# A change to a kernel

A Trainium2 kernel in raw Bass. Each change is traced through the code before it is run; then its result is given, and at the end why.

## The inputs

The reference program's inputs, by name, type and shape:

~~~text
x: float32 [32, 32, 512]
ctx_768: float32 [32, 257, 384]
mask_BxS_bk0: bool [32, 32]
L0_xattn_Wq: float32 [512, 512]
L0_xattn_Wkv: float32 [1024, 384]
L0_attn_Wq: float32 [512, 1024]
L0_attn_bq: float32 [1024]
L0_attn_Wk: float32 [512, 1024]
L0_attn_bk: float32 [1024]
L0_attn_Wv: float32 [512, 1024]
L0_attn_bv: float32 [1024]
L0_attn_Wb: float32 [512, 16]
L0_attn_bb: float32 [16]
L0_attn_Wfd: float32 [512, 16]
L0_attn_bfd: float32 [16]
L0_attn_fast_decay_bias: float32 [16]
L0_attn_Wsd: float32 [512, 16]
L0_attn_bsd: float32 [16]
L0_attn_slow_decay_bias: float32 [16]
L0_attn_Wfg: float32 [512, 16]
L0_attn_bfg: float32 [16]
L0_attn_Wsg: float32 [512, 16]
L0_attn_bsg: float32 [16]
L0_attn_Wg: float32 [512, 1024]
L0_attn_bg: float32 [1024]
L0_attn_onorm_w: float32 [64]
L0_attn_Wo: float32 [1024, 512]
L0_attn_bo: float32 [512]
L0_attn_resonance_flux: float32 []
L0_ffn_router_w: float32 [512, 8]
L0_ffn_gate_proj: float32 [8, 512, 1408]
L0_ffn_up_proj: float32 [8, 512, 1408]
L0_ffn_down_proj: float32 [8, 1408, 512]
~~~

## The kernel

This version passes the check below. Parts that the changes do not touch are left out, as marked.

~~~python
from contextlib import ExitStack, contextmanager
import concourse.bass as bass
from concourse import mybir
F32 = mybir.dt.float32
F32R = mybir.dt.float32r
U8 = mybir.dt.uint8
I32 = mybir.dt.int32
ALU = mybir.AluOpType
ACT = mybir.ActivationFunctionType
AX = mybir.AxisListType
P = 128
B, N, C = 32, 32, 512
TOK = B * N
NT = TOK // P
BT = P // N
KC = C // P
M, CY = 257, 384
KY = CY // P
HX, DX = 16, 32
HG = P // DX
H, DK = 16, 64
HC = H * DK // P
HALF = TOK // 2
TH = HALF // P
SG = B * H // P
BS = P // H
W = 8
NZ = 10
# ... lines 29 to 31 left out
E, F = 8, 1408
# ... lines 33 to 37 left out
NG = 5
EPS = 1e-5
# ... lines 40 to 42 left out
    def sem(name):
        made.append(nc.alloc_semaphore(name))
        return made[-1]
# ... lines 46 to 50 left out
        self.eng, self.sem, self.n, self.base = eng, sem, 0, 0
# ... lines 52 to 55 left out
def layer_norm(nc, tag, x_nat, xnT, ident, psum, row_scale=None, residual_T=None, before=None, after=None, xn=None):
    with ExitStack() as ctx:
        sb = lambda name, shape: ctx.enter_context(nc.sbuf_tensor(tag + name, shape, F32))
        sem = lambda name: ctx.enter_context(nc.semaphore(tag + name))
# ... lines 60 to 65 left out
        with nc.Block() as block:
# ... lines 67 to 106 left out
            def _(pe):
# ... lines 108 to 117 left out
                for t in range(NT):
# ... lines 119 to 121 left out
                    for k in range(KC):
                        mm = pe.transpose(psum[t % 2][:, k * P:(k + 1) * P], xn[:, t, k * P:(k + 1) * P], ident[:, :])
# ... lines 124 to 127 left out
def cross_attention(nc, d, ps, ident, x_nat, xnT, mask_scale):
    with ExitStack() as ctx:
        sb = lambda name, shape: ctx.enter_context(nc.sbuf_tensor(name, shape, F32))
        sem = lambda name: ctx.enter_context(nc.semaphore(name))
# ... lines 132 to 137 left out
        oT = sb("oT", [P, KC, TOK])
        mask_u8 = ctx.enter_context(nc.sbuf_tensor("mask_u8", [P, NT], U8))
        x_in, w_in, consts, vl_done, vl_copied, vl_out = (sem("x_in"), sem("xw_in"), sem("consts"), sem("vl_done"),
# ... lines 141 to 150 left out
        def constants(pool):
            ones = nc.gpsimd.memset(ident[:, :], 0.0)
# ... lines 153 to 166 left out
        def last_values(pe):
            pe.wait_ge(w_in, 48)
            pe.wait_ge(consts, 2)
            for k in range(KY):
                mm = pe.matmul(ps[7][0:B, :], ctx_last[:, k, :], wkv[:, k, C:2 * C], start=(k == 0), stop=(k == KY - 1))
# ... lines 172 to 175 left out
        with nc.Block() as block:
            @block.tensor
            def _(pe):
                for i in range(2 * KC):
                    c, hf = i % KC, i // KC
                    if i >= 4:
                        pe.wait_ge(q_copied, i - 3)
                    for k in range(KC):
                        mm = pe.matmul(ps[i % 4], wq[:, k, c * P:(c + 1) * P], xnT[:, k, hf * HALF:(hf + 1) * HALF],
# ... lines 185 to 187 left out
            def _(dve):
                for i in range(2 * KC):
                    c, hf = i % KC, i // KC
# ... lines 191 to 194 left out
def attend(nc, d, ps, ident, wkv, block_mask, qT, oT, vl_out):
    with ExitStack() as ctx:
        sb = lambda name, shape: ctx.enter_context(nc.sbuf_tensor(name, shape, F32))
        sem = ctx.enter_context(cleared_semaphores(nc))
# ... lines 199 to 212 left out
        t_done, t_copied, o_done, o_taken, qb_done = sem("t_done"), sem("t_copied"), sem("o_done"), sem("o_taken"), sem("qb_done")
# ... lines 214 to 221 left out
        with nc.Block() as block:
# ... lines 223 to 236 left out
            def _(pe):
                def keys_values(b, s, r):
                    pe.wait_ge(ctx_in[s], (r + 1) * 32)
                    for c in range(KC):
                        if not first(b):
                            pe.wait_ge(exp_done, (b - 1) * KC + c + 1)
                        for k in range(KY):
                            mm = pe.matmul(ps[c][:, 0:M], wkv[:, k, c * P:(c + 1) * P], ctxT[s][:, k, :],
# ... lines 245 to 248 left out
                    for m in range(2):
                        for k in range(KY):
                            mm = pe.matmul(ps[4 + m], ctxT[s][:, k, m * P:(m + 1) * P], wkv[:, k, C:2 * C],
# ... lines 252 to 259 left out
                def apply(b, s, values_ahead):
                    pe.wait_ge(norm_done, b + 1)
                    for m in range(3):
                        if m > 0 and values_ahead:
                            pe.wait_ge(v_copied, (b + 1) * 2 + m)
                        rows = P if m < 2 else 1
                        bank = [6, 4, 5][m]
                        for c in range(KC):
                            mm = pe.transpose(ps[bank][0:rows, c * P:(c + 1) * P], prob[s][:, c, m * P:m * P + rows],
# ... lines 269 to 273 left out
                    for c in range(KC):
# ... lines 275 to 277 left out
                        mm = pe.matmul(ps[7][:, cols], v_tail[s][:, cols], probT_tail[s][:, cols], start=False, stop=True)
# ... lines 279 to 352 left out
def project(nc, d, ps, ident, xnT, v_nat):
    with ExitStack() as ctx:
        sb = lambda name, shape: ctx.enter_context(nc.sbuf_tensor(name, shape, F32))
        sem = lambda name: ctx.enter_context(nc.semaphore(name))
        w = [sb(f"pw{n}", [P, KC, H * DK]) for n in "kqv"]
        bias = sb("p_bias", [P, 3, HC])
# ... lines 359 to 367 left out
        w_in = [sem(f"pw_in{n}") for n in "kqvg"]
        zeroed, consts, bias_done = sem("g_zeroed"), sem("p_consts"), sem("g_bias_done")
# ... lines 370 to 375 left out
        PJ_BANK = [0, 1, 7]
        with nc.Block() as block:
            @block.sync
            def _(sp):
# ... lines 380 to 388 left out
                sp.dma_start(g_bias2[H:2 * H, :], d["fast_decay_bias"]).then_inc(w_in[3], 16)
                sp.dma_start(g_bias2[2 * H:3 * H, :], d["slow_decay_bias"]).then_inc(w_in[3], 16)
                sp.dma_start(w[2][:, :, :], d["Wv"].rearrange("(k p) n -> p k n", p=P)).then_inc(w_in[2], 16)
# ... lines 392 to 398 left out
                sp.dma_start(d["gates"][0:NG * H, :], gates[:, :]).then_inc(gates_out, 16)
                sp.dma_start(d["gates"][NG * H:(NG + 1) * H, :], qq[:, :]).then_inc(gates_out, 16)
# ... lines 401 to 404 left out
            def _(pool):
                nc.gpsimd.memset(g_bias2[:, :], 0.0).then_inc(zeroed, 1)
                nc.gpsimd.memset(head_cols[:, :, :], 0.0).then_inc(consts, 1)
                pool.wait_ge(consts, 1)
                for c in range(HC):
                    for a in range(2):
                        nc.gpsimd.memset(head_cols[a * DK:(a + 1) * DK, c, 2 * c + a:2 * c + a + 1], 1.0).then_inc(consts, 1)
# ... lines 412 to 414 left out
            def _(pe):
                for hf in range(2):
                    cols = slice(hf * HALF, (hf + 1) * HALF)
                    n = hf * JOBS
                    for part in (0, 1, 3, 2):
                        if hf == 0:
                            pe.wait_ge(w_in[part], [64, 16, 16, 16 * (2 * NG + 2)][part])
                        for c in range(HC if part < 3 else 1):
                            if n >= 3:
                                pe.wait_ge(pj_used, n - 2)
                            for k in range(KC):
                                if part < 3:
                                    mm = pe.matmul(ps[PJ_BANK[n % 3]], w[part][:, k, c * P:(c + 1) * P], xnT[:, k, cols],
                                                   start=(k == 0), stop=(k == KC - 1))
                                else:
                                    mm = pe.matmul(ps[PJ_BANK[n % 3]][0:NG * H, :], w_gates[:, k, :], xnT[:, k, cols],
                                                   start=(k == 0), stop=(k == KC - 1))
                            mm.then_inc(pj_done, 1)
                            n += 1
                    pe.wait_ge(consts, 1 + 2 * HC)
                    if hf:
                        pe.wait_ge(qq_used, hf)
                    for c in range(HC):
                        pe.wait_ge(sq_done, hf * HC + c + 1)
                        pe.matmul(ps[6][0:H, :], head_cols[:, c, :], q_sq[c % 2][:, :],
                                  start=(c == 0), stop=(c == HC - 1)).then_inc(qq_mm, 1)
                    pe.wait_ge(pj_used, (hf + 1) * JOBS)
                    for t in range(hf * TH, (hf + 1) * TH):
                        tc = tile_cols(t)
                        for j in range(PAIRS):
# ... lines 445 to 449 left out
                            if j < 4:
                                for i in range(2):
                                    for a in range(2):
                                        rows = slice(a * DK, (a + 1) * DK)
                                        mm = pe.matmul(bank[a][:, i * 2 * P:(i + 1) * 2 * P], kqT[rows, 2 * j + i, 0, tc],
                                                       kqT[rows, 2 * j + i, :, tc], start=True, stop=True)
                            elif j < 6:
                                for i in range(4):
                                    for a in range(2):
                                        rows, c = slice(a * DK, (a + 1) * DK), (j - 4) * 4 + i
                                        mm = pe.matmul(bank[a][:, i * P:(i + 1) * P], vT[rows, c, tc], vT[rows, c, tc],
                                                       start=True, stop=True)
                            else:
                                for c in range(HC):
                                    mm = pe.transpose(bank[c // 4][:, (c % 4) * P:(c % 4 + 1) * P], vT[:, c, tc], ident[:, :])
                            mm.then_inc(pair_done, 1)
            def take_pair(eng, copy, a, t, j):
# ... lines 467 to 472 left out
                if j == 6:
                    copy(v_nat[:, t, a * 512:(a + 1) * 512], bank).then_inc(used, 1)
                    return
                for b in range(BT):
                    rows = slice(b * N, (b + 1) * N)
# ... lines 478 to 486 left out
            def _(dve):
                dve.wait_ge(w_in[3], 16 * (2 * NG + 2))
                nc.vector.tensor_tensor(g_bias[:, :], g_bias[:, :], g_bias2[:, :], ALU.add).then_inc(bias_done, 1)
                for hf in range(2):
                    for c in range(HC):
                        dve.wait_ge(pj_used, hf * JOBS + HC + c + 1)
                        if hf * HC + c >= 2:
                            dve.wait_ge(qq_mm, hf * HC + c - 1)
                        nc.vector.tensor_tensor(q_sq[c % 2][:, :], kqT[:, c, 1, :], kqT[:, c, 1, :], ALU.mult).then_inc(sq_done, 1)
                    dve.wait_ge(qq_mm, (hf + 1) * HC)
                    nc.vector.tensor_copy(qq[:, hf * HALF:(hf + 1) * HALF], ps[6][0:H, :]).then_inc(qq_used, 1)
# ... lines 498 to 501 left out
            def _(act):
                for hf in range(2):
                    cols = slice(hf * HALF, (hf + 1) * HALF)
                    if hf:
                        act.wait_ge(pair_done, hf * TH * PAIRS)
                    n = hf * JOBS
                    for part in (0, 1, 3, 2):
                        for c in range(HC if part < 3 else 1):
                            act.wait_ge(pj_done, n + 1)
                            if part == 3:
                                act.wait_ge(bias_done, 1)
                                nc.scalar.activation(gates[:, cols], ps[PJ_BANK[n % 3]][0:NG * H, :], ACT.Sigmoid,
                                                     bias=g_bias[:, 0:1]).then_inc(pj_used, 1)
                            else:
                                dst = vT[:, c, :] if part == 2 else kqT[:, c, part, :]
                                nc.scalar.activation(dst, ps[PJ_BANK[n % 3]], ACT.Silu,
                                                     bias=bias[:, part, c:c + 1]).then_inc(pj_used, 1)
# ... lines 519 to 522 left out
def recurrence(nc, d):
    with ExitStack() as ctx:
        sb = lambda name, shape: ctx.enter_context(nc.sbuf_tensor(name, shape, F32))
        sem = lambda name: ctx.enter_context(nc.semaphore(name))
# ... lines 527 to 529 left out
        outw = sb("r_outw", [P, SG, N, N])
        prod, q_prod = sb("r_prod", [P, PROD]), sb("r_qprod", [P, SG * N * N // 4])
        rkq, inv = sb("r_rkq", [P, SG, 2, N]), sb("r_inv", [P, SG, 2, N])
        bk2, rho, kap, tmp = sb("r_bk2", [P, SG, N]), sb("r_rho", [P, SG, N]), sb("r_kap", [P, SG, N]), sb("r_tmp", [P, SG, N])
        cf = prod[:, 0:SG * N * NZ].rearrange("p (s t k) -> p s t k", s=SG, t=N)
        mix, wz = sb("r_mix", [P, 3, NZ]), sb("r_wz", [P, SG, N, 3, NZ])
# ... lines 536 to 554 left out
        with nc.Block() as block:
            @block.sync
            def _(sp):
                sp.dma_start(rf[:, :], d["rf"].to_broadcast([P, 1])).then_inc(loaded, 16)
                for s in range(SG):
                    for i in range(BS):
                        b = s * BS + i
                        rows = slice(i * H, (i + 1) * H)
                        sp.dma_start(G[rows, s, :, :, :].rearrange("h i e n -> h i (e n)"),
                                     d["gram"][b * N:(b + 1) * N, :].rearrange("i (h e) -> h i e", h=H)).then_inc(loaded, 16)
                        sp.dma_start(gt[rows, s, :, :],
                                     d["gates"].rearrange("(g h) t -> h g t", h=H)[:, :, b * N:(b + 1) * N]).then_inc(loaded, 16)
                sp.wait_ge(zeroed, 3)
                sp.dma_start(d["x_slots"].rearrange("(s p) c -> p s c", p=P),
                             blank[:, None, :].to_broadcast([P, TILES, C])).then_inc(blank_out, 16)
                sp.wait_ge(blank_out, 16)
                sp.wait_ge(out_done, N * POOL_STEPS)
                for s in range(SG):
                    sp.dma_start(d["outw"][s * P:(s + 1) * P, :], outw[:, s, :, :].rearrange("p j t -> p (j t)")).then_inc(stored, 16)
                sp.wait_ge(stored, 16 * SG)
            @block.gpsimd
            def _(pool):
# ... lines 577 to 584 left out
                nc.gpsimd.memset(outw[:, :, :, :], 0.0).then_inc(zeroed, 1)
# ... lines 586 to 588 left out
                for i in range(N - 1, 0, -1):
                    n = N - i
                    part = q_prod[:, 0:SG * i * n].rearrange("p (s j t) -> p s j t", s=SG, j=i)
# ... lines 592 to 596 left out
                for t in range(N):
# ... lines 598 to 605 left out
                    nc.gpsimd.tensor_tensor(outsum[:, :, 0:m], outs[:, 0, :, 0:m], outs[:, 1, :, 0:m], ALU.add).then_inc(out_done, 1)
                    pool.wait_ge(out_done, n + 3)
                    nc.gpsimd.tensor_tensor(outw[:, :, 0:m, t], outsum[:, :, 0:m], G[:, :, 0:m, 1, t], ALU.mult).then_inc(out_done, 1)
            @block.scalar
            def _(act):
                act.wait_ge(sq_ready, 1)
                nc.scalar.activation(inv[:, :, :, :], rkq[:, :, :, :], ACT.Sqrt).then_inc(sq_done, 1)
                for t in range(N):
                    act.wait_ge(nm_ready, t + 1)
                    nc.scalar.activation(root[:, :, :], nm[:, :, :], ACT.Sqrt).then_inc(root_ready, 1)
            @block.vector
            def _(dve):
# ... lines 618 to 624 left out
                ts(rkq[:, :, 0, :], diag(0), 1e-6, None, ALU.add)
                ts(rkq[:, :, 1, :], gt[:, :, NG, :], 1e-6, None, ALU.add).then_inc(sq_ready, 1)
                rf1 = rf[:, 0:1]
                ts(mix[:, 0, 6:7], rf1, 0.0, 1.0, ALU.mult, ALU.add)
                ts(mix[:, 2, 8:9], rf1, 0.0, 1.0, ALU.mult, ALU.add)
                ts(mix[:, 0, 7:8], rf1, 2.0, None, ALU.mult)
                ts(mix[:, 2, 7:8], rf1, 2.0, None, ALU.mult)
                ts(mix[:, 1, 6:7], rf1, 1.0, None, ALU.mult)
                ts(mix[:, 1, 8:9], rf1, 1.0, None, ALU.mult)
                tt(mix[:, 0, 8:9], rf1, rf1, ALU.mult)
                tt(mix[:, 2, 6:7], rf1, rf1, ALU.mult)
                link(ts(mix[:, 1, 7:8], rf1, rf1, 1.0, ALU.mult, ALU.add))
                red(mix[:, :, 9:10], mix[:, :, 6:9], AX.X, ALU.add)
                ts(mix[:, :, 2:6:3], mix[:, :, 6:9:2], 2.0, None, ALU.mult)
                nc.vector.tensor_copy(mix[:, :, 3], mix[:, :, 7])
                nc.vector.tensor_copy(mix[:, :, 4], mix[:, :, 7])
                link(stt(mix[:, :, 0], mix[:, :, 6], 2.0, mix[:, :, 7], ALU.mult, ALU.add))
                link(stt(mix[:, :, 1], mix[:, :, 8], 2.0, mix[:, :, 7], ALU.mult, ALU.add))
                ts(mix[:, :, 0:6], mix[:, :, 0:6], CAP_SCALE, None, ALU.mult)
                link(ts(mix[:, :, 9:10], mix[:, :, 9:10], CAP_SCALE, None, ALU.mult))
                dve.wait_ge(sq_done, 1)
                link(nc.vector.reciprocal(rkq[:, :, :, :], inv[:, :, :, :]))
# ... lines 647 to 657 left out
                link(stt(tmp[:, :, :], beta, -2.0, kap[:, :, :], ALU.mult, ALU.add))
# ... lines 659 to 661 left out
                for x in range(6, 9):
                    ts(cf[:, :, :, x], beta, 0.0, 1.0, ALU.mult, ALU.add)
# ... lines 664 to 670 left out
                for s in range(SG):
                    ins = tt(wz[:, s, :, :, :], bc(cf[:, s, :, None, :], [N, 3, NZ]), bc(mix[:, None, :, :], [N, 3, NZ]), ALU.mult)
                link(ins)
                dve.wait_ge(bk_ready, 1)
                for i in range(N - 2, 0, -1):
                    n = N - 1 - i
                    part = prod[:, 0:SG * i * n].rearrange("p (s j t) -> p s j t", s=SG, j=i)
                    link(tt(part, bc(bk[:, :, i, 0:i][:, :, :, None], [SG, i, n]),
                            bc(G[:, :, i, 0, i + 1:N][:, :, None, :], [SG, i, n]), ALU.mult))
                    link(tt(G[:, :, 0:i, 0, i + 1:N], G[:, :, 0:i, 0, i + 1:N], part, ALU.subtract))
                dve.wait_ge(zeroed, 2)
                for t in range(N):
                    u, m = t % PSI, t + 1
                    if t:
                        link(tt(pr[:, :, :, 0:t], phi[:, :, :, 0:t], bc(G[:, None, :, 0:t, 0, t], [2, SG, t]), ALU.mult))
                        rows = [(x, min(x + W, m), min(x + W, t)) for x in range(0, m, W)]
                        parts, at = [], 0
                        for lo, hi, cols in rows:
# ... lines 689 to 691 left out
                        for (lo, hi, cols), part in zip(rows, parts):
                            for a in range(2):
                                ins = tt(part[:, a], G[:, :, lo:hi, 2, 0:cols],
                                         bc(pr[:, a, :, None, 0:cols], [SG, hi - lo, cols]), ALU.mult)
                        link(ins)
                        for (lo, hi, cols), part in zip(rows, parts):
                            ins = red(vp[:, :, :, lo:hi].rearrange("p a s i -> p (a s) i"),
                                      part.rearrange("p a s i j -> p (a s) i j"), AX.X, ALU.add)
                        link(ins)
                        nc.vector.tensor_copy(z[:, 0:2, :], vp[:, :, :, t])
                        for a in range(2):
                            ins = tt(dots[:, a, :, :, 0:t], vp[:, :, :, 0:t], bc(pr[:, a, None, :, 0:t], [2, SG, t]), ALU.mult)
                        link(ins)
                        link(red(z[:, 2:6, :], dots[:, :, :, :, 0:t].rearrange("p a b s t -> p (a b) s t"), AX.X, ALU.add))
                    link(tt(zz[:, :, :, :], wz[:, :, t, :, :], bc(z[:, :, :].rearrange("p k s -> p s k")[:, :, None, :], [SG, 3, NZ]), ALU.mult))
                    link(red(n2[:, :, :].rearrange("p r s -> p s r"), zz[:, :, :, :], AX.X, ALU.add))
                    if t >= PSI:
                        dve.wait_ge(out_done, (t - PSI + 1) * POOL_STEPS)
                    ts(nm[:, :, :], n2[:, 0:3:2, :], 0.0, None, ALU.max).then_inc(nm_ready, 1)
                    stt(psi[u][:, 0, :, 0:m], phi[:, 1, :, 0:m], rf1, phi[:, 0, :, 0:m], ALU.mult, ALU.add)
                    stt(psi[u][:, 1, :, 0:m], phi[:, 0, :, 0:m], rf1, phi[:, 1, :, 0:m], ALU.mult, ALU.add)
                    dve.wait_ge(root_ready, t + 1)
                    link(ts(root[:, :, :], root[:, :, :], 1.0, None, ALU.max))
                    nc.vector.reciprocal(cap[u][:, :, :], root[:, :, :]).then_inc(psi_ready, 1)
                    dve.wait_ge(psi_ready, t + 1)
                    if t < N - 1:
                        link(tt(cd[:, :, :], cap[u][:, :, :], gt[:, :, 1:3, t + 1].rearrange("p s e -> p e s"), ALU.mult))
                        tt(cdd[:, 0:2, :], cd[:, :, :], bc(cd[:, 0:1, :], [2, SG]), ALU.mult)
# ... lines 720 to 749 stand in the diff
                    s = t % 2
                    if t >= 2:
                        sp.wait_ge(o_done, t - 1)
                    for i in range(BT):
                        b = t * BT + i
                        sp.dma_start(outw[s][i * N:(i + 1) * N, :, i * N:(i + 1) * N],
# ... lines 756 to 854 stand in the diff
def route(nc, d, ps, xnT, xn3, weight, slot, slot_w, tile_expert):
    with ExitStack() as ctx:
        sb = lambda name, shape: ctx.enter_context(nc.sbuf_tensor(name, shape, F32))
        sem = lambda name: ctx.enter_context(nc.semaphore(name))
        router = sb("router", [P, KC, E])
        order = sb("order", [P, E])
        before_m, ones_m = sb("before_m", [P, P]), sb("ones_m", [P, P])
        lower8, steps, tile_no = sb("lower8", [P, E, E]), sb("steps", [P, NT]), sb("tile_no", [P, TILES])
        s, best, at_best, first = sb("s", [P, NT, E]), sb("best", [P, NT]), sb("at_best", [P, NT, E]), sb("first", [P, NT])
        tops = [sb(f"top{r}", [P, NT, E]) for r in range(2)]
        chosen, left, e = sb("chosen", [P, NT, E]), sb("left", [P, NT, E]), sb("expd", [P, NT, E])
        total = sb("r_total", [P, NT])
        spread, earlier, count = sb("spread", [P, NT, E, NT]), sb("earlier", [P, NT, E]), sb("count", [P, E])
        over, tiles, cube, start = sb("over", [P, E, NT]), sb("tiles", [P, E]), sb("cube", [P, E, E]), sb("start", [P, E])
        pos, picked = sb("pos", [P, NT, E]), sb("picked", [P, NT, E])
        slot_f, seen, which = sb("slot_f", [P, 2, NT]), sb("seen", [P, TILES, E - 1]), sb("which", [P, TILES])
        changed = sb("changed", [P, TILES])
        w_in, consts, scored, own, shifted, exp_done = sem("rt_in"), sem("rt_consts"), sem("scored"), sem("rt_own"), sem("shifted"), sem("rt_exp")
        counted, ranked, slots_ready, scattered = sem("counted"), sem("ranked"), sem("slots_ready"), sem("scattered")
        wide = lambda ap: ap[:, :, None].to_broadcast([P, NT, E])
        N_CONSTS = 4 + E + NT + (E - 1) + TILES
        with nc.Block() as block:
            @block.sync
            def _(sp):
                sp.dma_start(router[:, :, :], d["router_w"].rearrange("(k p) e -> p k e", p=P)).then_inc(w_in, 16)
            @block.gpsimd
            def _(pool):
                nc.gpsimd.memset(ones_m[:, :], 1.0).then_inc(consts, 1)
                nc.gpsimd.memset(lower8[:, :, :], 0.0).then_inc(consts, 1)
                pool.wait_ge(consts, 2)
                nc.gpsimd.affine_select(out=before_m[:, :], in_=ones_m[:, :], compare_op=ALU.is_gt, fill=0.0, base=0,
                                        pattern=[[1, P]], channel_multiplier=-1).then_inc(consts, 1)
                nc.gpsimd.memset(changed[:, 0:1], 1.0).then_inc(consts, 1)
                for x in range(E):
                    nc.gpsimd.memset(order[:, x:x + 1], float(E - x)).then_inc(consts, 1)
                for x in range(NT):
                    nc.gpsimd.memset(steps[:, x:x + 1], float(x * P)).then_inc(consts, 1)
                for x in range(1, E):
                    nc.gpsimd.memset(lower8[:, x, 0:x], 1.0).then_inc(consts, 1)
                for x in range(TILES):
                    nc.gpsimd.memset(tile_no[:, x:x + 1], float(x)).then_inc(consts, 1)
# ... lines 896 to 903 left out
            def _(pe):
                pe.wait_ge(w_in, 16)
                for t in range(NT):
                    for k in range(KC):
                        mm = pe.matmul(ps[0][:, t * E:(t + 1) * E], xnT[:, k, t * P:(t + 1) * P], router[:, k, :],
                                       start=(k == 0), stop=(k == KC - 1))
                mm.then_inc(scored, 1)
# ... lines 911 to 919 left out
            def _(dve):
# ... lines 921 to 923 left out
                dve.wait_ge(consts, N_CONSTS)
                link(nc.vector.tensor_copy(s[:, :, :], ps[0][:, 0:NT * E].rearrange("p (t e) -> p t e", e=E)))
                link(nc.vector.tensor_copy(left[:, :, :], s[:, :, :]))
                for rank in range(2):
                    top = tops[rank]
                    link(red(best[:, :], left[:, :, :], AX.X, ALU.max))
# ... lines 930 to 932 left out
                    link(tt(at_best[:, :, :], at_best[:, :, :], order[:, None, :].to_broadcast([P, NT, E]), ALU.mult))
                    link(red(first[:, :], at_best[:, :, :], AX.X, ALU.max))
                    link(tt(top[:, :, :], at_best[:, :, :], wide(first), ALU.is_equal))
                    if rank == 0:
                        link(nc.vector.scalar_tensor_tensor(left[:, :, :], top[:, :, :], -3e38, left[:, :, :], ALU.mult, ALU.add))
                link(tt(chosen[:, :, :], tops[0][:, :, :], tops[1][:, :, :], ALU.add))
                link(tt(spread[:, :, :, :], chosen[:, :, :].rearrange("p t e -> p e t")[:, None, :, :].to_broadcast([P, NT, E, NT]),
                        lower8[:, :, None, :].to_broadcast([P, NT, E, NT]), ALU.mult))
                link(red(earlier[:, :, :], spread[:, :, :, :], AX.X, ALU.add))
                red(count[:, :], chosen[:, :, :].rearrange("p t e -> p e t"), AX.X, ALU.add).then_inc(counted, 1)
                dve.wait_ge(exp_done, 1)
                link(tt(e[:, :, :], e[:, :, :], chosen[:, :, :], ALU.mult))
                link(red(total[:, :], e[:, :, :], AX.X, ALU.add))
                link(nc.vector.reciprocal(total[:, :], total[:, :]))
# ... lines 947 to 968 left out
def experts(nc, d, ps, ident, x_nat, slot, slot_w, tile_expert, out):
    with ExitStack() as ctx:
        sb = lambda name, shape, dt=F32: ctx.enter_context(nc.sbuf_tensor(name, shape, dt))
        sem = lambda name: ctx.enter_context(nc.semaphore(name))
# ... lines 973 to 989 left out
        GU_BANK, H_BANK, X_BANK, Y_BANK = 0, 3, 5, 6
# ... lines 991 to 993 left out
        with nc.Block() as block:
            @block.sync
            def _(sp):
# ... lines 997 to 1007 left out
                def load_down(s, e, g):
                    if s:
                        sp.wait_ge(dl_done, (s - 1) * NB + 2 * g + 2)
                    rows = group(g)
                    sp.dma_start(w_d[:, rows.start // P:rows.stop // P, :],
                                 d["down_proj"][bass.ds(e, 1), rows, :].rearrange("a (c p) n -> p (a c) n", p=P), cond=fresh).then_inc(d_in[g], 16)
# ... lines 1014 to 1025 left out
                for t in range(NT):
                    sp.wait_ge(summed, 2 * (t + 1))
                    sp.dma_start(out.rearrange("b n c -> (b n) c")[t * P:(t + 1) * P, :], x_nat[:, t, :]).then_inc(stored, 16)
                sp.wait_ge(stored, 16 * NT)
            @block.tensor
            def _(pe):
                def turn_x(s):
# ... lines 1033 to 1035 left out
                    for k in range(KC):
                        mm = pe.transpose(ps[X_BANK][:, k * P:(k + 1) * P], xs[s % 3][:, k * P:(k + 1) * P], ident[:, :])
                    mm.then_inc(x_turned, 1)
                def gate_up(n):
# ... lines 1040 to 1046 left out
                    for k in range(KC):
# ... lines 1048 to 1050 left out
                        mm = pe.matmul(bank, xl[s % 2][:, k, :], hi, start=False, stop=(k == KC - 1))
                    mm.then_inc(gu_done, 1)
                def turn_h(n):
# ... lines 1054 to 1056 left out
                    for c in range(width(n % NB) // P):
                        mm = pe.transpose(ps[H_BANK + n % 2][:, c * P:(c + 1) * P], hid[n % 2][:, c * P:(c + 1) * P], ident[:, :])
                    mm.then_inc(h_turned, 1)
                def down(n):
# ... lines 1061 to 1067 left out
                    for c in cs:
                        pe.matmul(bank, hh[n % 2][:, c, :], dh[n % 2][:, c, :], start=(b == 0 and c == 0), stop=False)
                        pe.matmul(bank, hh[n % 2][:, c, :], dl[n % 2][:, c, :], start=False, stop=False)
                        mm = pe.matmul(bank, hl[n % 2][:, c, :], dh[n % 2][:, c, :], start=False,
                                       stop=(b == NB - 1 and c == cs[-1]))
                    mm.then_inc(d_done, 1)
# ... lines 1074 to 1084 left out
            def _(act):
                def take_x(s):
                    act.wait_ge(x_turned, s + 1)
                    nc.scalar.copy(xh[s % 2][:, :, :].rearrange("p k n -> p (k n)"), ps[X_BANK]).then_inc(xh_done, 1)
                def store_y(s):
# ... lines 1090 to 1092 left out
                    nc.scalar.copy(y[s % 2][:, :], ps[Y_BANK + s % 2]).then_inc(y_ready, 1)
# ... lines 1094 to 1103 left out
                def split_down(n):
# ... lines 1105 to 1110 left out
                    nc.scalar.copy(dh[n % 2][:, 0:cs, :], w_d[:, b * (BLK // P):b * (BLK // P) + cs, :]).then_inc(dh_done, 1)
# ... lines 1112 to 1115 left out
                for n in range(STEPS + 2):
                    if n < STEPS:
# ... lines 1118 to 1121 left out
                        nc.scalar.activation(silu[n % 2][:, 0:bw], ps[GU_BANK + n % 3][:, 0:bw], ACT.Silu).then_inc(silu_done, 1)
# ... lines 1123 to 1203 left out
def perceiver_layer(nc, d, out):
    with ExitStack() as ctx:
        sb = lambda name, shape, dt=F32: ctx.enter_context(nc.sbuf_tensor(name, shape, dt))
        ps = [ctx.enter_context(nc.psum_tensor(f"bank{i}", [P, 512], F32))[:, :] for i in range(8)]
        ident = sb("ident", [P, P])
        x_nat = sb("x_nat", [P, NT, C])
# ... lines 1210 to 1214 left out
        with nc.sbuf_tensor("xnT", [P, KC, TOK], F32) as xnT:
            cross_attention(nc, d, ps, ident, x_nat, xnT, mask_scale)
            delta_rule(nc, d, ps, ident, x_nat, xnT)
            with nc.sbuf_tensor("xn3", [P, NT, C], F32) as xn3:
# ... lines 1219 to 1254 left out
~~~

## The check

Each version is built for the chip and then run in the instruction-level simulator with its race detector on. The run must end, and the outputs must be finite and agree with the reference within bounds. A version can fail by a data race, a semaphore race, a deadlock, NaN or inf, wrong values, a read of memory that it has not written, or a refusal by the build. The simulator fills memory that was never written with NaN and refuses most reads of bytes that still belong to an earlier tile.

## Change 1, to the kernel above

~~~diff
--- before.py
+++ after.py
@@ -720,30 +720,35 @@
                         link(tt(cdd[:, 2:3, :], cd[:, 1:2, :], cd[:, 1:2, :], ALU.mult))
                         tt(z[:, 6:9, :], n2[:, :, :], cdd[:, :, :], ALU.mult)
                         link(tt(phi[:, :, :, 0:m], psi[u][:, :, :, 0:m], bc(cd[:, :, :, None], [2, SG, m]), ALU.mult))
-def outputs(nc, d, ps, x_nat, xnT, v_nat):
+def outputs(nc, d, ps, ident, x_nat, xnT, v_nat):
     with ExitStack() as ctx:
         sb = lambda name, shape: ctx.enter_context(nc.sbuf_tensor(name, shape, F32))
         sem = lambda name: ctx.enter_context(nc.semaphore(name))
         wg, wo = sb("wg", [P, KC, H * DK]), sb("wo", [P, HC, C])
-        bg, w_norm, bo, eps = sb("bg", [P, HC]), sb("w_norm", [P, 1]), sb("bo", [P, C]), sb("o_eps", [P, 1])
-        same_head = sb("same_head", [P, P])
-        gT = sb("gT", [P, HC, TOK])
+        bg, ones, w_norm, bo = sb("bg_row", [1, HC, P]), sb("ones_row", [1, P]), sb("w_norm", [P, DK]), sb("bo", [P, C])
+        eps = sb("o_eps", [P, 1])
+        gate = sb("o_gate", [P, NT, H, DK])
         outw = [sb(f"o_outw{s}", [P, H, P]) for s in range(2)]
-        o_sq, o_g, o_rms = sb("o_sq", [P, HC, P]), sb("o_g", [P, HC, P]), sb("o_rms", [P, HC, P])
+        o_sq = sb("o_sq", [P, H, DK])
+        o_g = [sb(f"o_g{s}", [P, H, DK]) for s in range(2)]
+        oT = [sb(f"o_gT{s}", [P, HC, P]) for s in range(2)]
+        ss, rms, inv = sb("o_ss", [P, H]), sb("o_rms", [P, H]), [sb(f"o_inv{s}", [P, H]) for s in range(2)]
         w_in, t_in = sem("ow_in"), [sem(f"ot_in{s}") for s in range(2)]
-        consts, g_done, g_used = sem("o_consts"), sem("g_done"), sem("g_used")
-        o_done, o_squared, o_gated = sem("oo_done"), sem("o_squared"), sem("o_gated")
-        ss_done, rms_done, inv_done, normed, y_done, y_used = (sem("ss_done"), sem("rms_done"), sem("oinv_done"), sem("normed"),
-                                                               sem("y_done"), sem("y_used"))
-        x_bias, blocks_zero = sem("x_bias"), sem("blocks_zero")
+        consts, g_done, g_used, g_scaled = sem("o_consts"), sem("g_done"), sem("g_used"), sem("g_scaled")
+        blocks_zero, x_bias = sem("blocks_zero"), sem("x_bias")
+        o_done, o_squared, o_gated, ss_done, rms_done, inv_done, normed = (
+            sem("oo_done"), sem("o_squared"), sem("o_gated"), sem("ss_done"), sem("rms_done"), sem("oinv_done"), sem("normed"))
+        turned, oT_done, y_done, y_used = sem("o_turned"), sem("oT_done"), sem("y_done"), sem("y_used")
+        W_IN = 16 * (HC + 4)
+        O_BANK, T_BANK, Y_BANK = 0, 4, 6
         with nc.Block() as block:
             @block.sync
             def _(sp):
                 sp.dma_start(wg[:, :, :], d["Wg"].rearrange("(k p) n -> p k n", p=P)).then_inc(w_in, 16)
-                sp.dma_start(bg[:, :], d["bg"]).then_inc(w_in, 16)
+                for c in range(HC):
+                    sp.dma_start(bg[:, c, :], d["bg"].rearrange("p c -> c p")[c:c + 1, :]).then_inc(w_in, 16)
                 sp.dma_start(wo[:, :, :], d["Wo"].rearrange("(c p) n -> p c n", p=P)).then_inc(w_in, 16)
-                for a in range(2):
-                    sp.dma_start(w_norm[a * DK:(a + 1) * DK, :], d["onorm_w"]).then_inc(w_in, 16)
+                sp.dma_start(w_norm[:, :], d["onorm_w"].rearrange("k o -> o k").to_broadcast([P, DK])).then_inc(w_in, 16)
                 sp.dma_start(bo[:, :], d["bo"].to_broadcast([P, C])).then_inc(w_in, 16)
                 sp.wait_ge(blocks_zero, 2)
                 for t in range(NT):
@@ -756,99 +761,126 @@
                                      d["outw"][b * H:(b + 1) * H, :].rearrange("h (j t) -> j h t", j=N)).then_inc(t_in[s], 16)
             @block.gpsimd
             def _(pool):
+                nc.gpsimd.memset(ones[:, :], 1.0).then_inc(consts, 1)
+                nc.gpsimd.memset(eps[:, :], EPS).then_inc(consts, 1)
                 for s in range(2):
                     nc.gpsimd.memset(outw[s][:, :, :], 0.0).then_inc(blocks_zero, 1)
-                nc.gpsimd.memset(same_head[:, :], 0.0).then_inc(consts, 1)
-                nc.gpsimd.memset(eps[:, :], EPS).then_inc(consts, 1)
-                pool.wait_ge(consts, 2)
-                for a in range(2):
-                    nc.gpsimd.memset(same_head[a * DK:(a + 1) * DK, a * DK:(a + 1) * DK], 1.0).then_inc(consts, 1)
             @block.tensor
             def _(pe):
-                pe.wait_ge(w_in, 96)
-                for n in range(2 * HC):
-                    c, hf = n % HC, n // HC
+                pe.wait_ge(w_in, W_IN)
+                pe.wait_ge(consts, 2)
+                for n in range(2 * NT):
+                    t, hf = n // 2, n % 2
                     if n >= 4:
                         pe.wait_ge(g_used, n - 3)
                     for k in range(KC):
-                        mm = pe.matmul(ps[n % 4], wg[:, k, c * P:(c + 1) * P], xnT[:, k, hf * HALF:(hf + 1) * HALF],
-                                       start=(k == 0), stop=(k == KC - 1))
-                    mm.then_inc(g_done, 1)
-                pe.wait_ge(g_used, 2 * HC)
-                pe.wait_ge(consts, 4)
-                for t in range(NT):
+                        pe.matmul(ps[n % 4], xnT[:, k, t * P:(t + 1) * P], wg[:, k, hf * 512:(hf + 1) * 512], start=(k == 0), stop=False)
+                    pe.matmul(ps[n % 4], ones[:, :], bg[:, hf * 4:(hf + 1) * 4, :].rearrange("o c p -> o (c p)"),
+                              start=False, stop=True).then_inc(g_done, 1)
+                pe.wait_ge(g_used, 2 * NT)
+                def mix(t):
                     s = t % 2
                     pe.wait_ge(t_in[s], 16 * BT * (t // 2 + 1))
+                    if t >= 2:
+                        pe.wait_ge(o_squared, 2 * (t - 1))
+                        pe.wait_ge(o_gated, 2 * (t - 1))
+                    for h in range(H):
+                        mm = pe.matmul(ps[O_BANK + 2 * s + h // 8][:, (h % 8) * DK:(h % 8 + 1) * DK], outw[s][:, h, :],
+                                       v_nat[:, t, h * DK:(h + 1) * DK], start=True, stop=True)
+                    mm.then_inc(o_done, 1)
+                def project_out(t):
+                    s = t % 2
+                    pe.wait_ge(normed, t + 1)
                     if t:
-                        pe.wait_ge(y_used, t)
-                        pe.wait_ge(o_gated, 4 * t)
-                        pe.wait_ge(o_squared, 4 * t)
-                    for h in range(H):
-                        a, c = h % 2, h // 2
-                        mm = pe.matmul(ps[4 + 2 * a + c // 4][a * DK:(a + 1) * DK, (c % 4) * P:(c % 4 + 1) * P],
-                                       v_nat[:, t, h * DK:(h + 1) * DK], outw[s][:, h, :], start=True, stop=True)
-                    mm.then_inc(o_done, 1)
-                    pe.wait_ge(o_squared, 4 * (t + 1))
-                    for i in range(2):
-                        pe.matmul(ps[i], same_head[:, :], o_sq[:, 4 * i:4 * i + 4, :].rearrange("p c n -> p (c n)"),
-                                  start=True, stop=True).then_inc(ss_done, 1)
-                    pe.wait_ge(normed, t + 1)
+                        pe.wait_ge(oT_done, 2 * t)
                     for c in range(HC):
-                        mm = pe.matmul(ps[2], o_g[:, c, :], wo[:, c, :], start=(c == 0), stop=(c == HC - 1))
+                        mm = pe.transpose(ps[T_BANK + c // 4][:, (c % 4) * P:(c % 4 + 1) * P],
+                                          o_g[s][:, 2 * c:2 * c + 2, :].rearrange("p h k -> p (h k)"), ident[:, :])
+                        if c % 4 == 3:
+                            mm.then_inc(turned, 1)
+                    if t >= 2:
+                        pe.wait_ge(y_used, t - 1)
+                    for c in range(HC):
+                        if c % 4 == 0:
+                            pe.wait_ge(oT_done, 2 * t + c // 4 + 1)
+                        mm = pe.matmul(ps[Y_BANK + s], oT[s][:, c, :], wo[:, c, :], start=(c == 0), stop=(c == HC - 1))
                     mm.then_inc(y_done, 1)
+                mix(0)
+                for t in range(NT):
+                    if t + 1 < NT:
+                        mix(t + 1)
+                    project_out(t)
             @block.scalar
             def _(act):
-                act.wait_ge(w_in, 96)
-                for n in range(2 * HC):
-                    c, hf = n % HC, n // HC
+                for n in range(2 * NT):
+                    t, hf = n // 2, n % 2
                     act.wait_ge(g_done, n + 1)
-                    nc.scalar.activation(gT[:, c, hf * HALF:(hf + 1) * HALF], ps[n % 4], ACT.Silu, bias=bg[:, c:c + 1]).then_inc(g_used, 1)
-                act.wait_ge(consts, 4)
-                for t in range(NT):
+                    nc.scalar.activation(gate[:, t, hf * 8:(hf + 1) * 8, :].rearrange("p h k -> p (h k)"), ps[n % 4],
+                                         ACT.Silu).then_inc(g_used, 1)
+                def square(t):
                     act.wait_ge(o_done, t + 1)
                     if t:
-                        act.wait_ge(ss_done, 2 * t)
-                    for a in range(2):
-                        for i in range(2):
-                            rows = slice(a * DK, (a + 1) * DK)
-                            nc.scalar.activation(o_sq[rows, 4 * i:4 * i + 4, :].rearrange("p c n -> p (c n)"),
-                                                 ps[4 + 2 * a + i][rows, :], ACT.Square).then_inc(o_squared, 1)
-                    for i in range(2):
-                        act.wait_ge(ss_done, 2 * t + i + 1)
-                        if t and i == 0:
-                            act.wait_ge(normed, t)
-                        nc.scalar.activation(o_rms[:, 4 * i:4 * i + 4, :].rearrange("p c n -> p (c n)"), ps[i], ACT.Sqrt,
-                                             scale=1.0 / DK, bias=eps[:, 0:1]).then_inc(rms_done, 1)
+                        act.wait_ge(ss_done, t)
+                    for hf in range(2):
+                        nc.scalar.activation(o_sq[:, hf * 8:(hf + 1) * 8, :].rearrange("p h k -> p (h k)"),
+                                             ps[O_BANK + 2 * (t % 2) + hf], ACT.Square).then_inc(o_squared, 1)
+                def take_turned(t):
+                    if t >= 2:
+                        act.wait_ge(y_done, t - 1)
+                    for x in range(2):
+                        act.wait_ge(turned, 2 * t + x + 1)
+                        nc.scalar.copy(oT[t % 2][:, 4 * x:4 * x + 4, :].rearrange("p c n -> p (c n)"), ps[T_BANK + x]).then_inc(oT_done, 1)
+                for t in range(NT):
+                    square(t)
+                    if t:
+                        take_turned(t - 1)
+                    act.wait_ge(ss_done, t + 1)
+                    if t:
+                        act.wait_ge(inv_done, t)
+                    nc.scalar.activation(rms[:, :], ss[:, :], ACT.Sqrt, scale=1.0 / DK, bias=eps[:, 0:1]).then_inc(rms_done, 1)
+                take_turned(NT - 1)
             @block.vector
             def _(dve):
-                dve.wait_ge(w_in, 96)
-                dve.wait_ge(g_used, 2 * HC)
+                dve.wait_ge(w_in, W_IN)
+                for n in range(2 * NT):
+                    t, hf = n // 2, n % 2
+                    dve.wait_ge(g_used, n + 1)
+                    part = gate[:, t, hf * 8:(hf + 1) * 8, :]
+                    nc.vector.tensor_tensor(part, part, w_norm[:, None, :].to_broadcast([P, 8, DK]), ALU.mult).then_inc(g_scaled, 1)
                 for t in range(NT):
                     nc.vector.tensor_tensor(x_nat[:, t, :], x_nat[:, t, :], bo[:, :], ALU.add).then_inc(x_bias, 1)
-                    dve.wait_ge(o_done, t + 1)
-                    if t:
-                        dve.wait_ge(y_done, t)
-                    for a in range(2):
-                        for i in range(2):
-                            rows = slice(a * DK, (a + 1) * DK)
-                            dve.wait_ge(o_squared, 4 * t + 2 * a + i + 1)
-                            nc.vector.tensor_tensor(o_g[rows, 4 * i:4 * i + 4, :],
-                                                    ps[4 + 2 * a + i][rows, :].rearrange("p (c n) -> p c n", c=4),
-                                                    gT[rows, 4 * i:4 * i + 4, t * P:(t + 1) * P], ALU.mult).then_inc(o_gated, 1)
-                    dve.wait_ge(rms_done, 2 * (t + 1))
-                    nc.vector.reciprocal(o_rms[:, :, :], o_rms[:, :, :]).then_inc(inv_done, 1)
-                    dve.wait_ge(inv_done, t + 1)
-                    dve.wait_ge(o_gated, 4 * (t + 1))
-                    nc.vector.scalar_tensor_tensor(o_g[:, :, :], o_rms[:, :, :], w_norm[:, 0:1], o_g[:, :, :],
-                                                   ALU.mult, ALU.mult).then_inc(normed, 1)
+                dve.wait_ge(g_scaled, 2 * NT)
+                def add(t):
                     dve.wait_ge(y_done, t + 1)
                     dve.wait_ge(x_bias, t + 1)
-                    nc.vector.tensor_tensor(x_nat[:, t, :], x_nat[:, t, :], ps[2], ALU.add).then_inc(y_used, 1)
+                    nc.vector.tensor_tensor(x_nat[:, t, :], x_nat[:, t, :], ps[Y_BANK + t % 2], ALU.add).then_inc(y_used, 1)
+                for t in range(NT):
+                    s = t % 2
+                    dve.wait_ge(o_done, t + 1)
+                    if t >= 2:
+                        dve.wait_ge(turned, 2 * (t - 1))
+                    for hf in range(2):
+                        dve.wait_ge(o_squared, 2 * t + hf + 1)
+                        nc.vector.tensor_tensor(o_g[s][:, hf * 8:(hf + 1) * 8, :],
+                                                ps[O_BANK + 2 * s + hf].rearrange("p (h k) -> p h k", k=DK),
+                                                gate[:, t, hf * 8:(hf + 1) * 8, :], ALU.mult).then_inc(o_gated, 1)
+                    if t:
+                        dve.wait_ge(rms_done, t)
+                    nc.vector.tensor_reduce(ss[:, :], o_sq[:, :, :], AX.X, ALU.add).then_inc(ss_done, 1)
+                    if t:
+                        add(t - 1)
+                    dve.wait_ge(rms_done, t + 1)
+                    nc.vector.reciprocal(inv[s][:, :], rms[:, :]).then_inc(inv_done, 1)
+                    dve.wait_ge(inv_done, t + 1)
+                    dve.wait_ge(o_gated, 2 * (t + 1))
+                    nc.vector.tensor_tensor(o_g[s][:, :, :], o_g[s][:, :, :], inv[s][:, :, None].to_broadcast([P, H, DK]),
+                                            ALU.mult).then_inc(normed, 1)
+                add(NT - 1)
 def delta_rule(nc, d, ps, ident, x_nat, xnT):
     with nc.sbuf_tensor("v_nat", [P, NT, H * DK], F32) as v_nat:
         project(nc, d, ps, ident, xnT, v_nat)
         recurrence(nc, d)
-        outputs(nc, d, ps, x_nat, xnT, v_nat)
+        outputs(nc, d, ps, ident, x_nat, xnT, v_nat)
 SCRATCH = {"v_last": (B, C), "gram": (TOK, H * 3 * N), "gates": ((NG + 1) * H, TOK),
            "outw": (B * H, N * N),
            "x_slots": (TILES * P, C), "y_slots": (TILES * P, C)}
~~~

### Trace

1. Hunks in order.
 - Signature and buffers: `outputs` takes `ident`. `bg` becomes [1, HC, P], with `ones` [1, P] and `w_norm` [P, DK]. `gate` [P, NT, H, DK] replaces `gT`, `same_head` goes. `o_sq` is token-major, `o_g`, `oT` and `inv` are doubled, and `ss` and `rms` are [P, H].
 - Semaphores: `g_scaled`, `turned` and `oT_done` are new, and `W_IN = 16 * (HC + 4)`. Banks are O = 0..3, T = 4,5, Y = 6,7.
 - Sync: eight `bg` row loads and one broadcast `w_norm` load.
 - Pool: memsets of `ones` and `eps` on `consts`, then `outw`.
 - PE: gate as tokens x columns plus a K=1 bias matmul; `mix(t)`; `project_out(t)` with transposes; `mix` runs one tile ahead.
 - ACT: `Silu` without bias, `square`, `take_turned`, one `Sqrt` per tile.
 - DVE: scales the gate by `w_norm`, then gates, reduces, adds the previous tile, normalises.
 - Caller: `outputs(nc, d, ps, ident, ...)`.

2. Constants: HC = 8, NT = 8, H = 16, KC = 4, BT = 4, so W_IN = 192. Loads on `w_in`: wg 1, bg 8, wo 1, w_norm 1, bo 1, making 12 x 16 = 192. Every waiter waits for the whole sum, so no partial DMA count is trusted.

3. Load shapes. `bg[:, c, :]` is [1, 128]; the source `"p c -> c p"` cut at `c:c+1` is [1, 128], since the old `bg` [P, HC] took `d["bg"]` whole. The source may be strided in its last dim, which the Trainium skill on DMA describes as one descriptor per element: slow, and 128 descriptors are far below the 65,535 limit. `onorm_w` was loaded into [DK, 1], so `"k o -> o k"` is [1, 64], broadcast to [P, 64]. Shapes agree. Whether the builder wants a declaration for a strided load is not settled by a printed line.

4. Space. Removed: gT 32 KiB, o_sq, o_g and o_rms 12 KiB, same_head 0.5 KiB. Added: gate 32, o_sq 4, o_g 8, oT 8, bg 4, ones 0.5, w_norm 0.25 KiB and some hundreds of bytes. Growth is about 12.3 KiB. `outputs` holds about 107 KiB; with v_nat 32, xnT 16, x_nat 16 and ident 0.5 the sum is near 172 KiB, well below the 208 KiB usable. Unseen persistent tensors of the caller would need about 36 KiB to matter; the shown names there (mask, slots) are small.

5. Gate matmul. For n = 0: `xnT[:, k, 0:128]` is stationary [128, 128], `wg[:, k, 0:512]` moving, output ps[0] [128, 512]. The bias step has `ones` [1, 128] and bg[:, 0:4, :] flattened to [1, 512], `start=False`, into the bank whose k = 0 matmul had `start=True`. Column c*128+p receives bg[p, c], the same element the old per-partition bias gave. `hf*8:(hf+1)*8` heads x 64 = 512 columns. Values match. One group uses each bank at a time: n = 4 waits `g_used` 1, n = 15 waits 12, which frees n - 4.

6. Who orders `ones` and `eps`? PE waits `consts` 2, both memsets. ACT lost its own `consts` wait, yet reads `eps` in `Sqrt`. Is that read unordered? ACT first passes `act.wait_ge(g_done, n + 1)`, and PE makes that increment only after `pe.wait_ge(consts, 2)`. The chain orders it. `same_head`'s four-increment wait vanished with its memsets, and 2 is now the full count.

7. DVE gate scaling is in place on `part` after `g_used` n+1, with `w_norm` covered by `w_in`. The later read of `gate` in the O multiply follows `dve.wait_ge(g_scaled, 2 * NT)` = 16, needed because the Trainium skill's VectorE page says the engine's drain does not make a read-after-write safe.

8. `mix(t)`, banks 2s and 2s+1. t = 0 follows `g_used` 16, so all Silu reads of banks 0..3 are over. t = 2 waits `o_squared` 2 and `o_gated` 2, both halves of tile 0; t = 7 waits 12 of each, through tile 5. Each head writes its own 64 columns with `start=True, stop=True`; clearing bits harms nothing, since no head accumulates across instructions. Product: outw[j, t] transposed times v[j, k] gives o[t, k], the transpose of the old result.

9. Reload of `outw[s]`: tile 2 waits `o_done` 1 and tile 7 waits 6, each the last reader of that slot. `t_in[s]` at tile 2 needs 16*4*2 = 128; tile 2's loads start only after tile 0's were consumed, so two tiles never fill one count. Zeroing precedes the DMA through `blocks_zero` 2.

10. ACT against DVE on O banks: could both read one bank at once? DVE waits `o_squared` 2t+hf+1 before reading bank 2s+hf, so ACT has left it. ACT's hf = 1 read overlaps DVE's hf = 0 read on another bank. PE meanwhile writes the other pair. No collision.

11. Single buffers. `o_sq`: square(t) waits `ss_done` t, so the reduce of t-1 has read it; reduce(t) follows the DVE waits on `o_squared` 2t+1 and 2t+2. `ss`: reduce(t) waits `rms_done` t before overwriting. `rms`: Sqrt(t) waits `inv_done` t. For t = 3 these values are 3, 3 and 3, each exactly the previous reader.

12. Double buffers. `o_g[s]` at t = 2 waits `turned` 2, both transpose halves of tile 0; at t = 7 it waits 12. Transposing followed `normed`, so the DVE's own older write is ordered too. `inv[s]` at t+2 is rewritten after add(t), whose `y_done` t+1 lies behind `normed` t+1. The multiply by `inv` waits `inv_done` t+1 and `o_gated` 2(t+1). `oT[s]`: take_turned(2) waits `y_done` 1, the last reader of slot 0.

13. T and Y banks. project_out(t) waits `oT_done` 2t before reusing 4 and 5; ACT copies bank 4 after `turned` 2t+1 while PE fills bank 5. PE reads oT chunks 0..3 after `oT_done` 2t+1 and 4..7 after 2t+2. Y bank at t = 2 waits `y_used` 1, add(0). add(t-1) reads bank 6+(t-1)%2 while PE writes the other. Transposed chunk c puts head 2c + p//64 on row p, matching `"(c p) n"` of `wo`. `ident` was filled in `cross_attention` and already serves `project`.

14. Is there a cycle from the one-tile lead? PE: mix0, mix1, project_out(0) waits `normed` 1. DVE t = 0 needs `o_squared` 2, then `rms_done` 1; ACT supplies both without PE beyond mix0, giving `normed` 1. PE transposes; ACT in t = 1 does square(1) (`o_done` 2, `ss_done` 1 met), take_turned(0), so PE reaches `y_done` 1. DVE t = 1 has done reduce(1) before add(0), so ACT's `ss_done` 2 is met; then Sqrt(1), `normed` 2. PE's mix2 needs only tile 0's reads. A middle trip t = 4 repeats it: add(3) needs project_out(3), which needs take_turned(3), which ACT runs after square(4), whose `o_done` 5 came from mix(4) ahead of project_out(3). Last trip: no mix(8); ACT ends with `take_turned(NT - 1)`, DVE with `add(NT - 1)`. No cycle.

15. Operand legality and values. Every compute operand starts at partition 0; DVE takes at most one PSUM input per instruction; Pool touches SBUF only; PSUM writes are fp32 of at most 512 columns. The reduce over X of [P, 16, 64] gives per-token, per-head sums, and Sqrt(ss/64 + eps) then reciprocal gives the old normaliser. x_nat gains `bo` under `x_bias` before add(t) reads it.

16. Weighing: no fault was found. The riskiest new access is ACT's `eps` read with its direct wait gone; `act.wait_ge(g_done, n + 1)` behind `pe.wait_ge(consts, 2)` closes it. The tightest reuse, the T banks, closes on `pe.wait_ge(oT_done, 2 * t)`. What remains is a possible builder objection to the strided `bg` loads, which no printed line supports. The forecast is a pass.

Verdict before the run: it passes the check (chance of passing: 86 in 100).

### Result

The version was refused by the build.

~~~text
ValueError: Your last dimension for in_bg ap.ap=[[8, 128]] isn't contiguous! This results in O(n) DMAs for 1 element each. Fix or silence with `dma_start(..., allow_slow_non_contiguous=True)` or `with nc.allow_non_contiguous_dma(reason=...)`, which add [1, 1] padding
  line 1249, in perceiver_layer: delta_rule(nc, d, ps, ident, x_nat, xnT)
  line 883, in delta_rule: outputs(nc, d, ps, ident, x_nat, xnT, v_nat)
  line 745, in outputs: @block.sync
  line 749, in _: sp.dma_start(bg[:, c, :], d["bg"].rearrange("p c -> c p")[c:c + 1, :]).then_inc(w_in, 16)
~~~

## Trying a fix

The build refuses the source of one DMA: `in_bg` with `ap.ap=[[8, 128]]`, 128 elements at a step of 8. `d["bg"]` is [P, HC] with HC = 8, so `rearrange("p c -> c p")[c:c + 1, :]` walks down one column and steps over a row of 8 each time. The change set this off in its line `sp.dma_start(bg[:, c, :], ...)`; step 3 left the question open. The builder's flag would only silence the message. A repair has to load `bg` by whole rows and still add bg[p, c] to gate column c * 128 + p. A diagonal made on chip does so: `ones` [P, P] transposed times bg[k, c] * ident[k, p] leaves exactly bg[p, c] in every token row. The reordered `onorm_w` has 64 elements at step 1, so that load is contiguous.

~~~diff
--- before.py
+++ after.py
@@ -726,5 +726,6 @@
         sem = lambda name: ctx.enter_context(nc.semaphore(name))
         wg, wo = sb("wg", [P, KC, H * DK]), sb("wo", [P, HC, C])
-        bg, ones, w_norm, bo = sb("bg_row", [1, HC, P]), sb("ones_row", [1, P]), sb("w_norm", [P, DK]), sb("bo", [P, C])
+        bg, ones, w_norm, bo = sb("bg", [P, HC]), sb("o_ones", [P, P]), sb("w_norm", [P, DK]), sb("bo", [P, C])
+        bg_diag = sb("bg_diag", [P, HC, P])
         eps = sb("o_eps", [P, 1])
         gate = sb("o_gate", [P, NT, H, DK])
@@ -736,9 +737,9 @@
         w_in, t_in = sem("ow_in"), [sem(f"ot_in{s}") for s in range(2)]
         consts, g_done, g_used, g_scaled = sem("o_consts"), sem("g_done"), sem("g_used"), sem("g_scaled")
-        blocks_zero, x_bias = sem("blocks_zero"), sem("x_bias")
+        blocks_zero, x_bias, bg_ready = sem("blocks_zero"), sem("x_bias"), sem("bg_ready")
         o_done, o_squared, o_gated, ss_done, rms_done, inv_done, normed = (
             sem("oo_done"), sem("o_squared"), sem("o_gated"), sem("ss_done"), sem("rms_done"), sem("oinv_done"), sem("normed"))
         turned, oT_done, y_done, y_used = sem("o_turned"), sem("oT_done"), sem("y_done"), sem("y_used")
-        W_IN = 16 * (HC + 4)
+        W_IN = 16 * 5
         O_BANK, T_BANK, Y_BANK = 0, 4, 6
         with nc.Block() as block:
@@ -746,6 +747,5 @@
             def _(sp):
                 sp.dma_start(wg[:, :, :], d["Wg"].rearrange("(k p) n -> p k n", p=P)).then_inc(w_in, 16)
-                for c in range(HC):
-                    sp.dma_start(bg[:, c, :], d["bg"].rearrange("p c -> c p")[c:c + 1, :]).then_inc(w_in, 16)
+                sp.dma_start(bg[:, :], d["bg"]).then_inc(w_in, 16)
                 sp.dma_start(wo[:, :, :], d["Wo"].rearrange("(c p) n -> p c n", p=P)).then_inc(w_in, 16)
                 sp.dma_start(w_norm[:, :], d["onorm_w"].rearrange("k o -> o k").to_broadcast([P, DK])).then_inc(w_in, 16)
@@ -769,4 +769,5 @@
             def _(pe):
                 pe.wait_ge(w_in, W_IN)
+                pe.wait_ge(bg_ready, 1)
                 pe.wait_ge(consts, 2)
                 for n in range(2 * NT):
@@ -776,5 +777,5 @@
                     for k in range(KC):
                         pe.matmul(ps[n % 4], xnT[:, k, t * P:(t + 1) * P], wg[:, k, hf * 512:(hf + 1) * 512], start=(k == 0), stop=False)
-                    pe.matmul(ps[n % 4], ones[:, :], bg[:, hf * 4:(hf + 1) * 4, :].rearrange("o c p -> o (c p)"),
+                    pe.matmul(ps[n % 4], ones[:, :], bg_diag[:, hf * 4:(hf + 1) * 4, :].rearrange("p c n -> p (c n)"),
                               start=False, stop=True).then_inc(g_done, 1)
                 pe.wait_ge(g_used, 2 * NT)
@@ -843,4 +844,6 @@
             def _(dve):
                 dve.wait_ge(w_in, W_IN)
+                nc.vector.tensor_tensor(bg_diag[:, :, :], ident[:, None, :].to_broadcast([P, HC, P]),
+                                        bg[:, :, None].to_broadcast([P, HC, P]), ALU.mult).then_inc(bg_ready, 1)
                 for n in range(2 * NT):
                     t, hf = n // 2, n % 2
~~~

The `bg` load is again the row-contiguous one of the passing kernel. `w_in` now collects five loads, 80, and `W_IN` is 80. DVE builds `bg_diag` after that wait and needs nothing from PE, so `bg_ready` cannot close a cycle. `bg_diag` takes the 4 KiB of the old row buffer; only 32 bytes come on top. DVE's read of `ident` rests on the order between blocks. A second fault behind the refusal is the main risk, since nothing of this change has yet run. Chance of passing: 86 in 100.

The patched version passed the check.

The run confirms that the row load of `bg` and the diagonal product give gate values within bounds, and that `bg_ready` closes no cycle; the patched version was not run on a chip. The patch cures the fault. Loading by whole rows is one repair and not the only one, as the paragraph before the patch has it: the message also accepts the strided load once it is declared with `allow_slow_non_contiguous=True` or `nc.allow_non_contiguous_dma(reason=...)`, at one descriptor per element. The patch gives up the K=1 bias matmul for one with K=128, and PE's start behind the loads and the two `consts` memsets alone, since it also waits for a DVE product. No other printed place needs mending.

## Why change 1 failed

The deciding rule is the builder's, and it comes from the message: the last dimension of a DMA source may not step by more than 1, as it does here with 8, unless the slow transfer is declared. The Trainium skill's DMA page says that such a dimension lowers to one descriptor per element, and advises a rearrangement that makes the last dimension contiguous. Before the change `sp.dma_start(bg[:, :], d["bg"])` protected this place: it moved the tensor whole, each row contiguous, and gave ACT its bias per partition.

On a chip. The build refuses this version, so no program exists and nothing reaches a chip.

The trace in hindsight. Step 3 went wrong. It found the strided source and the 128 one-element descriptors, then closed with "slow, and 128 descriptors are far below the 65,535 limit" and left open whether the builder wants a declaration. Step 16 set it aside as an objection "which no printed line supports". A slow load was taken for a legal one: the chip's descriptor limit was tested and the builder's own check was not, although the check's list names a refusal by the build.

Step 9 counts correctly: tile 7's reload waits `t - 1` = 6, which covers tile 5, the last reader of slot 1. Step 4's total of about 107 KiB for `outputs` recounts correctly. The orderings of steps 6 to 14 agree with the passing run; the patched version adds one wait, on `bg_ready`, ahead of the gate matmuls and removes none.

To carry over. When a change slices or rearranges the DRAM side of a DMA, work out the step of the last dimension that has more than one element (the message prints `[[8, 128]]` for the [1, 128] slice); if it is more than 1, this builder refuses a plain `dma_start` in raw Bass, so load the tensor by its contiguous rows and change the layout on chip, as here, or declare the slow transfer and accept one descriptor per element.
